# A change to a kernel

A Trainium2 kernel in Tile for eight cores. Each change is traced through the code before it is run; then its result is given, and at the end why.

## The inputs

From the reference program:

~~~python
kernel_name = 'mk_conv_preact_d1_conv_nchw64_01a86f'
~~~

The reference program's inputs, by name, type and shape, before any split over the cores:

~~~text
x: bfloat16 [2048, 64, 16, 16]
L0_conv_w_up: bfloat16 [64, 64, 4, 4]
L0_conv_b_up: bfloat16 [64]
L0_conv_w_left: bfloat16 [64, 64, 4, 4]
L0_conv_b_left: bfloat16 [64]
L0_conv_w_right: bfloat16 [64, 64, 4, 4]
L0_conv_b_right: bfloat16 [64]
~~~

## The kernel

This version passes the check below.

~~~python
import numpy as np
import concourse.bass as bass
from concourse import mybir
from concourse.libnrt import PhysicalAddress, logical_to_physical_core_id, get_dma_mask_from_physical
F32 = mybir.dt.float32
BF16 = mybir.dt.bfloat16
ACT = mybir.ActivationFunctionType
OP = mybir.AluOpType
ET = mybir.EngineType
N_ARMS = 128
ROUNDS = [2, 2, 4] + [8] * 15
SLOTS = 4
PER = 128
PF = 3
TAPS = {
    "up": [(0, 0), (0, 1), (1, 1), (2, 1), (2, 2)],
    "left": [(1, 1), (2, 0), (2, 1), (2, 2), (3, 1)],
    "right": [(1, 1), (2, 1), (2, 2), (2, 3), (3, 3)],
}
CONVS = ["up", "left", "right"]
ORG = {"up": (0, 0), "left": (1, 0), "right": (1, 1)}
ADDS = {
    "up": [(2, 0, 3, 2, 1, 6), (3, 0, 2, 2, 1, 6), (1, 1, 2, 6, 3, 3)],
    "left": [(2, 0, 2, 2, 1, 6), (3, 1, 2, 2, 1, 6), (1, 1, 2, 5, 2, 4), (0, 1, 2, 7, 4, 2)],
    "right": [(2, 0, 2, 2, 1, 6), (3, 0, 2, 2, 1, 6), (1, 0, 2, 5, 3, 4), (0, 1, 2, 7, 3, 2), (4, 7, 1, 0, 0, 1)],
}
WRAPS = [
    (6 * 18 + 0, 6 * 18 + 12, 37, 4),
    (6 * 18 + 13, 6 * 18 + 1, 37, 4),
    (7 * 18 + 13, 7 * 18 + 1, 74, 2),
    (1 * 18 + 5, 13 * 18 + 5, 20, 4),
    (1 * 18 + 3, 13 * 18 + 15, 17, 4),
    (14 * 18 + 16, 2 * 18 + 4, 17, 4),
    (14 * 18 + 5, 2 * 18 + 5, 20, 4),
    (4 * 18 + 10, 16 * 18 + 10, 1, 1),
    (14 * 18 + 6, 2 * 18 + 6, 1, 1),
    (4 * 18 + 1, 16 * 18 + 13, 1, 1),
    (14 * 18 + 15, 2 * 18 + 3, 1, 1),
]
def input_shard_spec():
    return {}
def view(ap, off, dims):
    return bass.AP(ap.tensor, ap.offset + off, [ap.ap[0], *dims])
class Arm:
    def __init__(self, arm):
        self.rank = arm.logical % 8
        base = arm.logical - self.rank
        phys = [logical_to_physical_core_id(base + q, arm.node_id_4) for q in range(8)]
        masks = [get_dma_mask_from_physical(phys[q], phys[0]) for q in range(8)]
        root = PhysicalAddress.from_phys(phys[0], node_id=arm.node_id_4)
        self.to_root = dict(pid=root.pnc, routing_id=root.rid, dma_engine_mask=masks[self.rank])
        self.incs = [bin(m).count("1") for m in masks]
def relay(k):
    return 1 + k % 7
def kernel(tc, ins, outs):
    nc = tc.nc
    x, out = ins["x"], outs[0]
    xv = x[:, :, :, :].rearrange("(r j b) c h w -> r (b c) j (h w)", b=2, r=8)
    ov = out[:, :, :, :].rearrange("(r j b) c h w -> r (b c) j (h w)", b=2, r=8)
    import ml_dtypes
    eye = nc.inline_tensor(np.eye(64, dtype=ml_dtypes.bfloat16), name="eye")
    gm = np.kron(np.eye(64), np.ones((2, 2))).astype(np.float32) / 4
    gmat = nc.inline_tensor(gm, name="gmat")
    R = len(ROUNDS)
    offs = [sum(ROUNDS[:k]) for k in range(R)]
    at = [slice(o, o + p) for o, p in zip(offs, ROUNDS)]
    with (
        tc.sbuf_pool(name="const", bufs=1) as cp,
        tc.sbuf_pool(name="xp", bufs=7) as xp,
        tc.sbuf_pool(name="rl", bufs=2) as lp,
        tc.sbuf_pool(name="recv", bufs=SLOTS) as rp,
        tc.sbuf_pool(name="small", bufs=4) as sp,
        tc.psum_pool(name="ps", bufs=2) as pp,
        tc.psum_pool(name="pst", bufs=1) as pt,
    ):
        wsb = cp.tile([64, 3, 2, 1024], BF16, name="wsb")
        bsb = cp.tile([1, 3, 2, 64], BF16, name="bsb")
        eyesb = cp.tile([64, 64], BF16, name="eyesb")
        gsb = cp.tile([128, 128], F32, name="gsb")
        wl = cp.tile([128, 3, 5, 128], BF16, name="wl")
        ones = cp.tile([1, 512], BF16, name="ones")
        warm = cp.tile([1, 1], F32, name="warm")
        ys = [cp.tile([128, 8, 18, 18], BF16, name=f"y{i}") for i in range(4)]
        xts = [xp.tile([128, 8, 256], BF16, name="xt") for _ in range(PF)]
        nc.vector.memset(warm[:], 1.0)
        nc.scalar.activation(out=warm[:], in_=warm[:], func=ACT.Sqrt)
        rls = {PF: lp.tile([128, 8, 256], BF16, name="rl")}
        for arm in tc.SwitchCoreId([ET.SP], n=N_ARMS):
            r = arm.logical % 8
            for k in range(PF):
                nc.sync.dma_start(out=xts[k][:, : ROUNDS[k]], in_=xv[r][:, at[k]])
            if r == relay(PF):
                nc.sync.dma_start(out=rls[PF][:, : ROUNDS[PF]], in_=xv[0][:, at[PF]])
        nc.gpsimd.dma_start(out=gsb[:], in_=gmat[:])
        nc.scalar.dma_start(out=eyesb[:], in_=eye[:])
        for v, n in enumerate(CONVS):
            wd = ins["L0_conv_w_" + n][:, :, :, :].rearrange("o c h w -> o (c h w)")
            nc.scalar.dma_start(
                out=wsb[:, v], in_=bass.AP(wd.tensor, wd.offset, [wd.ap[0], [0, 2], wd.ap[1]])
            )
        for v, n in enumerate(CONVS):
            bd = ins["L0_conv_b_" + n][:]
            nc.gpsimd.dma_start(out=bsb[:, v], in_=bass.AP(bd.tensor, bd.offset, [[0, 1], [0, 2], bd.ap[0]]))
        nc.gpsimd.memset(wl[0:64, :, :, 64:128], 0.0)
        nc.gpsimd.memset(wl[64:128, :, :, 0:64], 0.0)
        nc.vector.memset(ones[:], 1.0)
        for i, y in enumerate(ys):
            eng = nc.vector if i == 0 else nc.gpsimd
            eng.memset(view(y[:], 0, [[324, 8], [17 * 18, 2], [1, 18]]), 0.0)
            eng.memset(view(y[:], 0, [[324, 8], [18, 18], [17, 2]]), 0.0)
        for v in range(3):
            wps = pp.tile([128, 5, 64], BF16, name="wps", tag=f"cv{v}")
            for t, (a, b) in enumerate(TAPS[CONVS[v]]):
                src = view(wsb[:], v * 2048 + a * 4 + b, [[16, 128]])
                nc.tensor.transpose(wps[:, t], src, eyesb[:])
            nc.scalar.copy(wl[0:64, v, :, 0:64], wps[0:64])
            nc.vector.tensor_copy(wl[64:128, v, :, 64:128], wps[64:128])
        for k, P in enumerate(ROUNDS):
            xt = xts[k]
            y = ys[k % 4]
            st = sp.tile([128, 8, 6], F32, name="st")
            for j in range(P):
                nc.vector.bn_stats(out=st[:, j], in_=xt[:, j])
            sq = sp.tile([128, 8, 2], F32, name="sq")
            mean2 = view(st[:], 1, [[6, P], [3, 2]])
            m2 = view(st[:], 2, [[6, P], [3, 2]])
            nc.vector.tensor_tensor(out=sq[:, :P], in0=mean2, in1=mean2, op=OP.mult)
            nc.vector.scalar_tensor_tensor(out=m2, in0=m2, scalar=1.0 / 128, in1=sq[:, :P], op0=OP.mult, op1=OP.add)
            sps = pt.tile([128, 8, 2], F32, name="sps")
            nc.tensor.matmul(sps[:, :P], gsb[:], st[:, :P, 1:3], start=True, stop=False)
            nc.tensor.matmul(sps[:, :P], gsb[:], st[:, :P, 4:6], start=False, stop=True)
            mv = sp.tile([128, 2, 8], F32, name="mv")
            nc.vector.tensor_copy(mv[:, :, :P], sps[:, :P].rearrange("p j s -> p s j"))
            var = sp.tile([128, 8], F32, name="var")
            rstd = sp.tile([128, 8], F32, name="rstd")
            nmr = sp.tile([128, 8], F32, name="nmr")
            mean, e2 = mv[:, 0, :P], mv[:, 1, :P]
            nc.vector.scalar_tensor_tensor(out=var[:, :P], in0=mean, scalar=-1.0, in1=mean, op0=OP.mult, op1=OP.mult)
            nc.vector.tensor_tensor(out=var[:, :P], in0=var[:, :P], in1=e2, op=OP.add)
            nc.vector.tensor_scalar(out=var[:, :P], in0=var[:, :P], scalar1=0.0, scalar2=1e-5, op0=OP.max, op1=OP.add)
            nc.scalar.activation(out=var[:, :P], in_=var[:, :P], func=ACT.Sqrt)
            nc.vector.reciprocal(rstd[:, :P], var[:, :P])
            nc.vector.scalar_tensor_tensor(
                out=nmr[:, :P], in0=mean, scalar=-1.0, in1=rstd[:, :P], op0=OP.mult, op1=OP.mult
            )
            for j in range(P):
                nc.scalar.activation(
                    out=y[:, j, 1:17, 1:17],
                    in_=xt[:, j].rearrange("p (h w) -> p h w", h=16),
                    func=ACT.Identity,
                    bias=nmr[:, j : j + 1],
                    scale=rstd[:, j : j + 1],
                )
            for d, s, step, n in WRAPS:
                nc.scalar.copy(view(y[:], d, [[324, P], [step, n]]), view(y[:], s, [[324, P], [step, n]]))
            for v, n in enumerate(CONVS):
                ps = pp.tile([128, 8, 8, 8], F32, name="cps", tag=f"cv{v}")
                nc.tensor.matmul(
                    ps[:, :P], bsb[:, v].rearrange("a b o -> a (b o)"), ones[:, : P * 64], start=True, stop=False
                )
                for t, (a, b) in enumerate(TAPS[n]):
                    rhs = view(y[:], a * 18 + b, [[324, P], [36, 8], [2, 8]])
                    nc.tensor.matmul(ps[:, :P], wl[:, v, t], rhs, start=False, stop=t == 4)
                r0, c0 = ORG[n]
                for i, j, rows, di, dj, w in ADDS[n]:
                    pin = view(ps[:], i * 8 + j, [[64, P], [di * 8 + dj, rows], [1, w]])
                    xio = view(
                        xt[:], (2 * i + r0) * 16 + 2 * j + c0, [[256, P], [di * 32 + dj * 2, rows], [2, w]]
                    )
                    nc.vector.tensor_tensor(out=xio, in0=xio, in1=pin, op=OP.add)
            recv = rp.tile([128, 7, 8 * 256], BF16, name="recv")
            f = k + PF
            shared = [recv[:]]
            if f < R:
                xts.append(xp.tile([128, 8, 256], BF16, name="xt"))
                shared.append(xts[f][:])
            if f + 1 < R:
                rls[f + 1] = lp.tile([128, 8, 256], BF16, name="rl")
            with tc.collective(
                replica_groups=[list(range(8))], shared_outs=shared, sems=2, alternate_barrier_sems=True
            ) as cc:
                for arm in tc.SwitchCoreId([ET.Pool, ET.SP], n=N_ARMS):
                    me = Arm(arm)
                    r = me.rank
                    if r:
                        cc.remote_dma(
                            recv[:, r - 1, : P * 256],
                            xt[:, :P].rearrange("p j f -> p (j f)"),
                            remote_sem=cc.sems[0],
                            **me.to_root,
                        )
                        if f < R and r == relay(f):
                            cc.remote_dma(
                                xts[f][:, : ROUNDS[f]].rearrange("p j f -> p (j f)"),
                                rls[f][:, : ROUNDS[f]].rearrange("p j f -> p (j f)"),
                                remote_sem=cc.sems[1],
                                **me.to_root,
                            )
                        if f < R:
                            nc.sync.dma_start(out=xts[f][:, : ROUNDS[f]], in_=xv[r][:, at[f]])
                        if f + 1 < R and r == relay(f + 1):
                            nc.sync.dma_start(out=rls[f + 1][:, : ROUNDS[f + 1]], in_=xv[0][:, at[f + 1]])
                    else:
                        cc.wait_entry_barrier(synchronizes=shared)
                        cc.wait_inc(cc.sems[0], sum(me.incs[1:]), acquire=[recv[:]])
                        if f < R:
                            cc.wait_inc(cc.sems[1], me.incs[relay(f)], acquire=[xts[f][:]])
                        nc.sync.dma_start(out=ov[0][:, at[k]], in_=xt[:, :P])
                        for q in range(1, 8):
                            nc.sync.dma_start(
                                out=ov[q][:, at[k]],
                                in_=recv[:, q - 1, : P * 256].rearrange("p (j f) -> p j f", f=256),
                            )
~~~

## The check

Each version is built for the chip and then run in the instruction-level simulator with its race detector on. The run must end, and the outputs must be finite and agree with the reference within bounds. A version can fail by a data race, a semaphore race, a deadlock, NaN or inf, wrong values, a read of memory that it has not written, or a refusal by the build. The simulator fills memory that was never written with NaN and refuses most reads of bytes that still belong to an earlier tile. Tile gives a tile its slot at its first write; tiles of one tag take their slots in the order in which the code first writes them, while other ready work may be reordered; a deadlock over slots is found when the kernel is built. The race detector takes semaphore waits and drains, with what follows from them, as order. Queue order serves between TensorE's matmuls and transposes, except in the row-tile case below; on another engine it does not order a compute instruction's write after an earlier compute instruction's read, whatever the distance. It also counts as data races, when nothing orders them, two engines on one PSUM bank and 32-partition quadrant, reads included; two matmuls from different row tiles of one tiling mode into one bank and quadrant; and two Pool instructions in which different Q7 cores both read or both write the same 16 partitions, the cores being counted from each operand's start partition. A wait on an engine's compute instruction covers its earlier compute instructions. Most reads of SBUF or PSUM bytes last written under another tensor's name are refused, padding included.

## Change 1, to the kernel above

~~~diff
--- before.py
+++ after.py
@@ -8,10 +8,14 @@
 OP = mybir.AluOpType
 ET = mybir.EngineType
 N_ARMS = 128
-ROUNDS = [2, 2, 4] + [8] * 15
+ROUNDS = [2, 4, 3] + [8] * 16
+OWN = 10
 SLOTS = 4
-PER = 128
-PF = 3
+STREAMS = 3
+PF = 6
+PER = sum(ROUNDS)
+PER0 = sum(ROUNDS[:OWN])
+assert 7 * PER + PER0 == 1024
 TAPS = {
     "up": [(0, 0), (0, 1), (1, 1), (2, 1), (2, 2)],
     "left": [(1, 1), (2, 0), (2, 1), (2, 2), (3, 1)],
@@ -50,74 +54,75 @@
         root = PhysicalAddress.from_phys(phys[0], node_id=arm.node_id_4)
         self.to_root = dict(pid=root.pnc, routing_id=root.rid, dma_engine_mask=masks[self.rank])
         self.incs = [bin(m).count("1") for m in masks]
-def relay(k):
-    return 1 + k % 7
 def kernel(tc, ins, outs):
     nc = tc.nc
     x, out = ins["x"], outs[0]
-    xv = x[:, :, :, :].rearrange("(r j b) c h w -> r (b c) j (h w)", b=2, r=8)
-    ov = out[:, :, :, :].rearrange("(r j b) c h w -> r (b c) j (h w)", b=2, r=8)
+    xv = x[:, :, :, :].rearrange("(j b) c h w -> (b c) j (h w)", b=2)
+    ov = out[:, :, :, :].rearrange("(j b) c h w -> (b c) j (h w)", b=2)
     import ml_dtypes
     eye = nc.inline_tensor(np.eye(64, dtype=ml_dtypes.bfloat16), name="eye")
     gm = np.kron(np.eye(64), np.ones((2, 2))).astype(np.float32) / 4
     gmat = nc.inline_tensor(gm, name="gmat")
     R = len(ROUNDS)
     offs = [sum(ROUNDS[:k]) for k in range(R)]
-    at = [slice(o, o + p) for o, p in zip(offs, ROUNDS)]
+    def at(r, k):
+        o = (PER0 + (r - 1) * PER if r else 0) + offs[k]
+        return slice(o, o + ROUNDS[k])
     with (
         tc.sbuf_pool(name="const", bufs=1) as cp,
-        tc.sbuf_pool(name="xp", bufs=7) as xp,
-        tc.sbuf_pool(name="rl", bufs=2) as lp,
+        tc.sbuf_pool(name="xp", bufs=1) as xp,
         tc.sbuf_pool(name="recv", bufs=SLOTS) as rp,
         tc.sbuf_pool(name="small", bufs=4) as sp,
         tc.psum_pool(name="ps", bufs=2) as pp,
         tc.psum_pool(name="pst", bufs=1) as pt,
     ):
-        wsb = cp.tile([64, 3, 2, 1024], BF16, name="wsb")
+        scratch = rp.tile([128, 7, 2048], BF16, name="recv")
+        wsb = scratch[0:64, :3, :]
         bsb = cp.tile([1, 3, 2, 64], BF16, name="bsb")
         eyesb = cp.tile([64, 64], BF16, name="eyesb")
         gsb = cp.tile([128, 128], F32, name="gsb")
         wl = cp.tile([128, 3, 5, 128], BF16, name="wl")
         ones = cp.tile([1, 512], BF16, name="ones")
         warm = cp.tile([1, 1], F32, name="warm")
-        ys = [cp.tile([128, 8, 18, 18], BF16, name=f"y{i}") for i in range(4)]
-        xts = [xp.tile([128, 8, 256], BF16, name="xt") for _ in range(PF)]
-        nc.vector.memset(warm[:], 1.0)
-        nc.scalar.activation(out=warm[:], in_=warm[:], func=ACT.Sqrt)
-        rls = {PF: lp.tile([128, 8, 256], BF16, name="rl")}
+        ys = [cp.tile([128, 8, 18, 18], BF16, name=f"y{i}") for i in range(3)]
+        xbuf = [xp.tile([128, 8, 256], BF16, name=f"xt{i}") for i in range(7)]
+        small = ROUNDS.index(8)
+        xts = [cp.tile([128, P, 256], BF16, name=f"xs{P}") for P in ROUNDS[:small]]
+        xts += [xbuf[i % 7] for i in range(R - small)]
+        nc.scalar.dma_start(out=eyesb[:], in_=eye[:])
         for arm in tc.SwitchCoreId([ET.SP], n=N_ARMS):
             r = arm.logical % 8
-            for k in range(PF):
-                nc.sync.dma_start(out=xts[k][:, : ROUNDS[k]], in_=xv[r][:, at[k]])
-            if r == relay(PF):
-                nc.sync.dma_start(out=rls[PF][:, : ROUNDS[PF]], in_=xv[0][:, at[PF]])
-        nc.gpsimd.dma_start(out=gsb[:], in_=gmat[:])
-        nc.scalar.dma_start(out=eyesb[:], in_=eye[:])
+            for k in range(OWN):
+                nc.sync.dma_start(out=xts[k][:, : ROUNDS[k]], in_=xv[:, at(r, k)])
         for v, n in enumerate(CONVS):
             wd = ins["L0_conv_w_" + n][:, :, :, :].rearrange("o c h w -> o (c h w)")
             nc.scalar.dma_start(
-                out=wsb[:, v], in_=bass.AP(wd.tensor, wd.offset, [wd.ap[0], [0, 2], wd.ap[1]])
+                out=wsb[:, v].rearrange("o (b f) -> o b f", b=2),
+                in_=bass.AP(wd.tensor, wd.offset, [wd.ap[0], [0, 2], wd.ap[1]]),
             )
+        nc.gpsimd.dma_start(out=gsb[:], in_=gmat[:])
         for v, n in enumerate(CONVS):
             bd = ins["L0_conv_b_" + n][:]
             nc.gpsimd.dma_start(out=bsb[:, v], in_=bass.AP(bd.tensor, bd.offset, [[0, 1], [0, 2], bd.ap[0]]))
-        nc.gpsimd.memset(wl[0:64, :, :, 64:128], 0.0)
-        nc.gpsimd.memset(wl[64:128, :, :, 0:64], 0.0)
+        nc.vector.memset(warm[:], 1.0)
+        nc.scalar.activation(out=warm[:], in_=warm[:], func=ACT.Sqrt)
+        nc.vector.memset(wl[0:64, :, :, 64:128], 0.0)
+        nc.vector.memset(wl[64:128, :, :, 0:64], 0.0)
         nc.vector.memset(ones[:], 1.0)
         for i, y in enumerate(ys):
             eng = nc.vector if i == 0 else nc.gpsimd
             eng.memset(view(y[:], 0, [[324, 8], [17 * 18, 2], [1, 18]]), 0.0)
             eng.memset(view(y[:], 0, [[324, 8], [18, 18], [17, 2]]), 0.0)
-        for v in range(3):
-            wps = pp.tile([128, 5, 64], BF16, name="wps", tag=f"cv{v}")
-            for t, (a, b) in enumerate(TAPS[CONVS[v]]):
-                src = view(wsb[:], v * 2048 + a * 4 + b, [[16, 128]])
-                nc.tensor.transpose(wps[:, t], src, eyesb[:])
-            nc.scalar.copy(wl[0:64, v, :, 0:64], wps[0:64])
-            nc.vector.tensor_copy(wl[64:128, v, :, 64:128], wps[64:128])
-        for k, P in enumerate(ROUNDS):
-            xt = xts[k]
-            y = ys[k % 4]
+        def weights():
+            for v in range(3):
+                wps = pp.tile([128, 5, 64], BF16, name="wps", tag=f"cv{v}")
+                for t, (a, b) in enumerate(TAPS[CONVS[v]]):
+                    src = view(wsb, v * 2048 + a * 4 + b, [[16, 128]])
+                    nc.tensor.transpose(wps[:, t], src, eyesb[:])
+                nc.scalar.copy(wl[0:64, v, :, 0:64], wps[0:64])
+                nc.vector.tensor_copy(wl[64:128, v, :, 64:128], wps[64:128])
+        def stats(k):
+            P, xt = ROUNDS[k], xts[k]
             st = sp.tile([128, 8, 6], F32, name="st")
             for j in range(P):
                 nc.vector.bn_stats(out=st[:, j], in_=xt[:, j])
@@ -143,6 +148,9 @@
             nc.vector.scalar_tensor_tensor(
                 out=nmr[:, :P], in0=mean, scalar=-1.0, in1=rstd[:, :P], op0=OP.mult, op1=OP.mult
             )
+            return rstd, nmr
+        def normalize(k, rstd, nmr):
+            P, xt, y = ROUNDS[k], xts[k], ys[k % 3]
             for j in range(P):
                 nc.scalar.activation(
                     out=y[:, j, 1:17, 1:17],
@@ -153,6 +161,8 @@
                 )
             for d, s, step, n in WRAPS:
                 nc.scalar.copy(view(y[:], d, [[324, P], [step, n]]), view(y[:], s, [[324, P], [step, n]]))
+        def convs(k):
+            P, xt, y = ROUNDS[k], xts[k], ys[k % 3]
             for v, n in enumerate(CONVS):
                 ps = pp.tile([128, 8, 8, 8], F32, name="cps", tag=f"cv{v}")
                 nc.tensor.matmul(
@@ -168,16 +178,15 @@
                         xt[:], (2 * i + r0) * 16 + 2 * j + c0, [[256, P], [di * 32 + dj * 2, rows], [2, w]]
                     )
                     nc.vector.tensor_tensor(out=xio, in0=xio, in1=pin, op=OP.add)
-            recv = rp.tile([128, 7, 8 * 256], BF16, name="recv")
-            f = k + PF
-            shared = [recv[:]]
-            if f < R:
-                xts.append(xp.tile([128, 8, 256], BF16, name="xt"))
-                shared.append(xts[f][:])
-            if f + 1 < R:
-                rls[f + 1] = lp.tile([128, 8, 256], BF16, name="rl")
+        def exchange(k):
+            P, xt, f = ROUNDS[k], xts[k], k + PF
+            recv = rp.tile([128, 7, 2048], BF16, name="recv")
             with tc.collective(
-                replica_groups=[list(range(8))], shared_outs=shared, sems=2, alternate_barrier_sems=True
+                replica_groups=[list(range(8))],
+                shared_outs=[recv[:]],
+                sems=1,
+                alternate_barrier_sems=True,
+                stream=f"s{k % STREAMS}",
             ) as cc:
                 for arm in tc.SwitchCoreId([ET.Pool, ET.SP], n=N_ARMS):
                     me = Arm(arm)
@@ -189,25 +198,25 @@
                             remote_sem=cc.sems[0],
                             **me.to_root,
                         )
-                        if f < R and r == relay(f):
-                            cc.remote_dma(
-                                xts[f][:, : ROUNDS[f]].rearrange("p j f -> p (j f)"),
-                                rls[f][:, : ROUNDS[f]].rearrange("p j f -> p (j f)"),
-                                remote_sem=cc.sems[1],
-                                **me.to_root,
-                            )
-                        if f < R:
-                            nc.sync.dma_start(out=xts[f][:, : ROUNDS[f]], in_=xv[r][:, at[f]])
-                        if f + 1 < R and r == relay(f + 1):
-                            nc.sync.dma_start(out=rls[f + 1][:, : ROUNDS[f + 1]], in_=xv[0][:, at[f + 1]])
+                        if OWN <= f < R:
+                            nc.sync.dma_start(out=xts[f][:, : ROUNDS[f]], in_=xv[:, at(r, f)])
                     else:
-                        cc.wait_entry_barrier(synchronizes=shared)
+                        cc.wait_entry_barrier(synchronizes=[recv[:]])
                         cc.wait_inc(cc.sems[0], sum(me.incs[1:]), acquire=[recv[:]])
-                        if f < R:
-                            cc.wait_inc(cc.sems[1], me.incs[relay(f)], acquire=[xts[f][:]])
-                        nc.sync.dma_start(out=ov[0][:, at[k]], in_=xt[:, :P])
+                        if k < OWN and k < 2:
+                            nc.sync.dma_start(out=ov[:, at(0, k)], in_=xt[:, :P])
                         for q in range(1, 8):
                             nc.sync.dma_start(
-                                out=ov[q][:, at[k]],
+                                out=ov[:, at(q, k)],
                                 in_=recv[:, q - 1, : P * 256].rearrange("p (j f) -> p j f", f=256),
                             )
+                        if k < OWN and k >= 2:
+                            nc.sync.dma_start(out=ov[:, at(0, k)], in_=xt[:, :P])
+        with tc.manual_schedule(engines={ET.PE, ET.DVE, ET.Activation}):
+            weights()
+            normalize(0, *stats(0))
+            for k in range(R):
+                if k + 1 < R:
+                    normalize(k + 1, *stats(k + 1))
+                convs(k)
+                exchange(k)
~~~

### Trace

Step 1. Hunks in diff order.
- Constants: ROUNDS has 19 entries. OWN = 10, PF = 6 and STREAMS = 3 appear, and PER and PER0 are derived and asserted.
- `relay` goes. `xv` and `ov` lose the rank axis, and `at` becomes a function of (r, k).
- Pools: `xp` drops to bufs=1 with seven names, and `rl` goes. The weight staging moves into a `recv`-tagged `scratch`. `ys` falls from four to three, and three small `xs{P}` tiles come from `cp`.
- Prologue: ten loads per rank. The `wsb` destination is rearranged, and the `wl` memsets move from Pool to DVE.
- The body splits into `weights`, `stats`, `normalize`, `convs` and `exchange`.
- Collective: `shared_outs` is recv only, with one semaphore and a stream name by k % 3. The refill comes from HBM on ranks 1..7 only. Root output is gated by `k < OWN`.
- The driver runs under `manual_schedule` for PE, DVE and Activation, with stats and normalize one round ahead.

Step 2. Does the batch split cover the output? PER = 2+4+3+16·8 = 137 and PER0 = 2+4+3+7·8 = 65, so 7·137+65 = 1024 and the assertion holds. Rank 1 starts at 65, and rank 7 at 65+822 = 887, ending at 1024. Rank 0's round 9 has offset 9+48 = 57 and ends at 65. Ranks 1..7 are stored for every k, and rank 0 for k = 0..9 through the two complementary conditions `k < 2` and `k >= 2`. In `"(j b) c h w -> (b c) j (h w)"` b has stride 64·256 and c has 256, so they merge. Each image pair is stored exactly once.

Step 3. Which buffer holds which round? `small` = 3. Rounds 0, 1, 2 use xs2, xs4 and xs3, whose names are distinct, so bufs=1 makes no slot conflict. Rounds 3..18 use xbuf[(k-3) % 7]. The prologue loads rounds 0..9, which is the three small tiles and xbuf 0..6 once each.
- At k = 4, f = 10 is the first refill, into xbuf[0], last held by round 3. In general f-7 = k-1, the round whose exchange was issued just before.
- At k = 12, f = 18 goes into xbuf[1], last held by round 11.
- At k = 13, f = 19 fails `OWN <= f < R`.

The refill must follow the previous round's `cc.remote_dma` read of the same named tile. Both accesses name the same `xt{i}`, so the dependency is visible to Tile. First use of round 10 is `stats(10)` in loop trip 9, after exchange(4) in program order.

Step 4. Root never refills. What do rounds 10..18 read there? xbuf[0] on rank 0 still holds round 3's finished sum under the same name, so the bytes are written. Round 10 normalises it and adds a convolution again. Values grow modestly, the variance is floored by `max 0` and 1e-5, and nothing of it is stored. No NaN and no foreign tile arises.

Step 5. On rank 0, is the store of round 3 ordered before DVE's adds of round 10 into xbuf[0]? The store is `nc.sync.dma_start(out=ov[:, at(0, k)], in_=xt[:, :P])` in arm 0 of exchange(3). The following write in program order is the refill in exchange(4), which exists only in arms 1..7. If the wait for the old reader were attached only inside those arms, core 0 would lose it. Tile tracks write-after-read from its access history, but how it joins arms of `SwitchCoreId` is not printed. The store itself is a tracked reader that precedes the DVE write. No printed line shows the edge dropped; this remains the largest open point.

Step 6. Recv slots. `scratch` is first written by the Activation weight DMAs before the loop. It takes slot 0, then recv of rounds 0, 1, 2 take slots 1, 2, 3, and round 3 reuses slot 0. Scratch's last readers are the transposes in `weights()`, the first thing PE does in the scheduled block, so the release arrives without needing any exchange. The peers' writes into root's slot are gated by the collective's entry barrier over recv, with `wait_entry_barrier(synchronizes=[recv[:]])` on root. No slot cycle is found.

Step 7. Is the scratch view sound? `wsb = scratch[0:64, :3, :]` has row pieces of 2048, and `wsb[:, v]` is [64, 2048], split as b=2 by 1024 to match the `[0, 2]` source. The transposes read v·2048 + a·4+b + 16·i for i < 128, at most v·2048 + 15 + 2032, inside piece v. `view` takes `ap.ap[0]`, 64 partitions. All those bytes come from the same tile's DMA. Recv stores read only `: P * 256`, which is what the senders write.

Step 8. Streams and semaphores. Exchanges 0, 3, 6 share s0 and alternate barrier semaphores; the others fall on s1 and s2. All senders of round k add to `cc.sems[0]` and root waits for `sum(me.incs[1:])`, the total of ranks 1..7. The relay semaphore and its waits were removed with its only producer, the relay DMA. How streams allocate semaphores is unseen. The printed counts agree, and each core runs the same order of collectives.

Step 9. Can the fixed engine order deadlock? DVE does weights, stats(0), stats(1), adds(0), stats(2), and so on. PE does transposes, stats matmuls 0 and 1, convs(0), then stats(2). The single `sps` slot needs only its own round's `mv` copy, which precedes the adds on DVE. Conv slots need the same round's adds, and the stats ahead of those depend on no later conv. Activation runs Sqrt then normalize. With three `ys`, normalize(3) rewrites y0 after convs(0), which PE issued two rounds earlier. Refills are five trips ahead. Every edge points backward.

Step 10. Space and operand rules. Removed are wsb at 12288 bytes, one y at 5184 and rl at 8192 per partition; added is 9·512 = 4608. The total shrinks. PSUM stays at six banks of cv plus one for sps. The moved DVE memsets write SBUF at partitions 0 and 64, which is legal. The two evacuation copies of `wps` read partitions 0-63 and 64-127, disjoint quadrants; the PSUM page of the Trainium skill makes bank × quadrant the conflict unit. The bf16 transposes have unit step and 64 columns, an even run, as that page asks.

Step 11. Weighing. No certain fault was met. The riskiest new access is DVE's in-place add into a root xbuf whose refill is absent, after root's store of the same tile; the tracked read `in_=xt[:, :P]` under one tile name orders it, provided arms are joined per core. The second risk is the three streams' semaphore reuse. The forecast is a pass, and a data race in that place if it fails.

Verdict before the run: it passes the check (chance of passing: 66 in 100).

### Result

The version passed the check.

## Why change 1 passed

A near version read memory that it had not written, or went out of bounds:

~~~text
concourse.bass_interp.WorkerFailure: Worker process crashed during simulation: 1 (exit code 1)
Worker 1 raised RuntimeError: Attempt to read data for sbuf tensor xt_2974 (id: 67) accessed memory that's uninitialized
~~~

From that version to this one:

~~~diff
--- before.py
+++ after.py
@@ -71,5 +71,5 @@
     with (
         tc.sbuf_pool(name="const", bufs=1) as cp,
-        tc.sbuf_pool(name="xp", bufs=9) as xp,
+        tc.sbuf_pool(name="xp", bufs=1) as xp,
         tc.sbuf_pool(name="recv", bufs=SLOTS) as rp,
         tc.sbuf_pool(name="small", bufs=4) as sp,
@@ -86,9 +86,8 @@
         warm = cp.tile([1, 1], F32, name="warm")
         ys = [cp.tile([128, 8, 18, 18], BF16, name=f"y{i}") for i in range(3)]
-        def new_xt(k):
-            if ROUNDS[k] == 8:
-                return xp.tile([128, 8, 256], BF16, name="xt")
-            return cp.tile([128, ROUNDS[k], 256], BF16, name=f"xt{k}")
-        xts = [new_xt(k) for k in range(OWN)]
+        xbuf = [xp.tile([128, 8, 256], BF16, name=f"xt{i}") for i in range(7)]
+        small = ROUNDS.index(8)
+        xts = [cp.tile([128, P, 256], BF16, name=f"xs{P}") for P in ROUNDS[:small]]
+        xts += [xbuf[i % 7] for i in range(R - small)]
         nc.scalar.dma_start(out=eyesb[:], in_=eye[:])
         for arm in tc.SwitchCoreId([ET.SP], n=N_ARMS):
@@ -183,6 +182,4 @@
             P, xt, f = ROUNDS[k], xts[k], k + PF
             recv = rp.tile([128, 7, 2048], BF16, name="recv")
-            if OWN <= f < R:
-                xts.append(new_xt(f))
             with tc.collective(
                 replica_groups=[list(range(8))],
~~~

The easiest break is rank 0 from round 10 on. The refill `if OWN <= f < R: nc.sync.dma_start(out=xts[f]...` stands only under `if r:`, yet `stats`, `normalize` and `convs` run for all 19 rounds on every core. Rank 0 therefore computes nine rounds, 10 to 18, for which it never loads an input.

What keeps this legal is `xts += [xbuf[i % 7] for i in range(R - small)]`. Rounds 3, 10 and 17 are one tile object, xbuf[0], and rounds 4, 11 and 18 are xbuf[1]. Rank 0's prologue wrote all seven as rounds 3 to 9, so `bn_stats` of round 10 reads bytes written under that same name: round 3's finished sums. They are finite, and the `k < OWN` gates keep the results out of `ov`.

The near version called `xts.append(new_xt(f))`, a fresh `xt` tile per refill, which rank 0 never writes before its first read. Its message, "sbuf tensor xt_2974 ... uninitialized", fits that. Ranks 1 to 7 refill each fresh tile in full, so by the code the reader is on rank 0, and its first such read is `bn_stats` of round 10. The message names neither the round nor the instruction, and how its `Worker 1` maps to ranks is not shown. The deciding rule, that most reads need bytes written under the reader's tensor name, comes from the check and the message.

On a chip. No chip run of this version is shown, and a pass in the simulator leaves that open.

The trace in hindsight. Step 4 decided it: "xbuf[0] on rank 0 still holds round 3's finished sum under the same name". That is the point the near version lacked. One slip does not touch the verdict: step 8 puts only exchanges 0, 3 and 6 on s0 and the others on s1 and s2, but by `k % STREAMS` exchanges 9, 12, 15 and 18 fall on s0 too. The recount of the other numbers agrees: 7·137+65 = 1024, round 18 in xbuf[1], 4608 bytes added.

Step 11 named as risks the ordering of rank 0's store against its later in-place adds and the streams' semaphore reuse, and left out the initialised bytes, though the near run shows that these were the sharper risk. Step 5 rested on how arms are joined and step 8 on how streams allocate semaphores, neither printed. The pass settles both as far as the simulator's detector reports.

To carry over. When a refill exists only in some cores' arms while all cores compute on the tile, check that each core without the refill has earlier written that same named tile, and that its surplus results are never stored.
